# A change to a kernel

A Trainium2 kernel in raw Bass. Each change is traced through the code before it is run; then its result is given, and at the end why.

## The inputs

From the reference program:

~~~python
kernel_name = 'mk_flamingo_gated_d1_seqx_r4_2de49d'
~~~

The reference program's inputs, by name, type and shape:

~~~text
x: float32 [2, 1024, 256]
ctx_768: float32 [2, 64, 192]
mask_1x1xSxS2_bk0: bool [1, 1, 1024, 64]
g_xattn: float32 [1]
g_ffn: float32 [1]
L0_xattn_ln_gamma: float32 [256]
L0_xattn_ln_beta: float32 [256]
L0_xattn_Wq: float32 [256, 1024]
L0_xattn_Wkv: float32 [192, 2048]
L0_xattn_Wo: float32 [1024, 256]
L0_xattn_bo: float32 [256]
L0_ffn_gate_w: float32 [16, 256]
L0_ffn_w1: float32 [16, 256, 512]
L0_ffn_w2: float32 [16, 512, 256]
~~~

## The kernel

This version passes the check below. Parts that the changes do not touch are left out, as marked.

~~~python
from contextlib import ExitStack
import concourse.bass as bass
from concourse import mybir
F32 = mybir.dt.float32
F32R = mybir.dt.float32r
BF16 = mybir.dt.bfloat16
F16 = mybir.dt.float16
U32 = mybir.dt.uint32
I32 = mybir.dt.int32
U8 = mybir.dt.uint8
ALU = mybir.AluOpType
ACT = mybir.ActivationFunctionType
AX = mybir.AxisListType
P = 128
BATCH, SEQ, DIM = 2, 1024, 256
TOKENS = BATCH * SEQ
TILES = TOKENS // P
PER_BATCH = SEQ // P
DC = DIM // P
KEYS, CTX = 64, 192
HEADS, HDIM = 16, 64
INNER = HEADS * HDIM
HC = INNER // P
HK = HEADS * KEYS
HALF = HK // 2
EXPERTS, FF = 16, 512
FC = FF // P
CAPACITY = int(1.25 * TOKENS * 2 / EXPERTS)
SLOT_TILES = -(-CAPACITY // P)
SLOTS = [min(P, CAPACITY - P * j) for j in range(SLOT_TILES)]
# ... lines 31 to 33 left out
MASKED = 1e30
SCALE = HDIM ** -0.5
class Count:
    def __init__(self, engine, sem):
        self.engine, self.sem, self.base, self.k = engine, sem, 0, 0
    def done(self, instruction):
        self.k += 1
        instruction.then_inc(self.sem, 1)
        self.engine.wait_ge(self.sem, self.base + self.k)
    def mark(self, instruction):
        self.k += 1
        instruction.then_inc(self.sem, 1)
    def sync(self):
        wait(self.engine, self.sem, self.base + self.k)
    def carry(self, scratch, one):
        wait(self.engine, self.sem, self.base + self.k)
        self.k += 1
        self.engine.tensor_tensor(scratch[:, :], one[:, :], one[:, :], ALU.mult).then_inc(self.sem, 1)
# ... lines 52 to 60 left out
def wait(engine, sem, value):
    if not isinstance(value, int) or value > 0:
        engine.wait_ge(sem, value)
def build(nc, x, ctx_in, mask, g_xattn, g_ffn, ln_gamma, ln_beta, wq, wkv, wo, bo, gate_w, w1, w2, out):
    z2_rows = nc.dram_tensor("z2_rows", [TOKENS, DIM], F32, kind="Internal").ap()
    x_rows = x.rearrange("b (t p) d -> (b t) p d", p=P)
    x_load = x.rearrange("b (t p) d -> p (b t) d", p=P)
# ... lines 68 to 70 left out
    with ExitStack() as held:
        def sb(name, shape, dt=F32):
            return held.enter_context(nc.sbuf_tensor(name, shape, dt))
        def pb(name, shape, dt=F32):
            return held.enter_context(nc.psum_tensor(name, shape, dt))
        def sem(name):
            return held.enter_context(nc.semaphore(name))
        ctx_sb = sb("ctx_sb", [P, CTX])
        wkv_a = sb("wkv_a", [P, 2 * INNER])
        wkv_b = sb("wkv_b", [CTX - P, 2 * INNER])
        wq_sb = sb("wq_sb", [P, DC, INNER])
        wo_sb = sb("wo_sb", [P, HC, DIM])
        ctxT = sb("ctxT", [P, 2, P])
        wqT = sb("wqT", [P, HC, DIM])
        k_diag = sb("k_diag", [P, HC, BATCH, P])
        v_diag = sb("v_diag", [P, HC, BATCH, P])
        score_t = sb("score_t", [P, 2 * DC * BATCH * HK], F32R)
        value_t = sb("value_t", [P, 2 * BATCH * HC * DIM], F32R)
        n = DC * BATCH * HK
        score_w = [score_t[:, k * n:(k + 1) * n].rearrange("p (c b k) -> p c b k", c=DC, b=BATCH) for k in range(2)]
        value_w = [value_t[:, k * n:(k + 1) * n].rearrange("p (b c d) -> p b c d", b=BATCH, c=HC) for k in range(2)]
        ident = sb("ident", [P, P])
        ident_b = sb("ident_b", [P, P], BF16)
        before = sb("before", [P, P], BF16)
# ... lines 95 to 97 left out
        token1 = sb("token1", [P, TILES])
        spare = sb("spare", [P, COLS])
        zeros = sb("zeros", [P, DIM])
        power = sb("power", [P, TILES])
        eps_c = sb("eps_c", [P, 1])
        minus = sb("minus", [P, 1])
        pool_scratch = sb("pool_scratch", [P, 1])
# ... lines 105 to 115 stand in the diff
        seen_r = sb("seen_r", [P, PER_BATCH])
        nan_row = sb("nan_row", [P, PER_BATCH])
        x_all = sb("x_all", [P, TILES, DIM])
        stats1 = sb("stats1", [P, TILES, 6])
        mv1 = sb("mv1", [P, TILES, 2])
        ln_a = sb("ln_a", [P, TILES])
        ln_b = sb("ln_b", [P, TILES])
        ln_c = sb("ln_c", [P, TILES])
        ln_d = sb("ln_d", [P, TILES])
        ln_r = sb("ln_r", [P, TILES])
        ln_nb = sb("ln_nb", [P, TILES])
        z1 = sb("z1", [P, DIM])
        xn_full = sb("xn_full", [P, DC, P])
        xn = sb("xn", [P, 2, 2, DC, P], F32R)
        probs = sb("probs", [P, 2, HEADS, KEYS])
        row_low = sb("row_low", [P, HEADS])
        row_sum = sb("row_sum", [P, 2, HEADS])
# ... lines 133 to 139 stand in the diff
        l2 = sb("l2", [P, 2, 4])
        z2 = sb("z2", [P, 2, DIM])
        z2T = sb("z2T", [P, DC, P])
        gexp = sb("gexp", [P, 2, EXPERTS])
        gden = sb("gden", [P, 2, EXPERTS])
        prob = sb("prob", [P, 2, EXPERTS])
        prob0 = sb("prob0", [P, 2, EXPERTS])
# ... lines 147 to 154 left out
        both = sb("both", [P, 2, EXPERTS], BF16)
# ... lines 156 to 178 left out
        def w1_hl(p, k):
            return score_t[:, (4 * p + k) * 1024:(4 * p + k + 1) * 1024].rearrange("p (c f) -> p c f", c=DC)
# ... lines 181 to 185 left out
        def x_hl(p, k):
            n, at = DC * CAPACITY, 4 * FC * CAPACITY
            return value_t[:, at + (2 * p + k) * n:at + (2 * p + k + 1) * n].rearrange("p (c s) -> p c s", c=DC)
        ps_scores = pb("ps_scores", [P, 4, 512])
        ps_pT = pb("ps_pT", [P, 2, 512])
        ps_out = pb("ps_out", [P, 512])
        ps_misc = pb("ps_misc", [P, 512])
        ps_z2T = ps_scores[:, 3, 0:DIM]
        ps_zT = ps_misc[:, 0:DIM]
        ps_attn = ps_out[:, 0:DIM]
        ps_logits = ps_scores[:, 2, 0:32].rearrange("p (a e) -> p a e", a=2)
        ps_count = ps_scores[:, 2, 32:64].rearrange("p (a e) -> p a e", a=2)
        ps_table = ps_scores[:, 2, 64:64 + 3 * COLS]
        def near_end(e):
            return isinstance(e, int) and e >= EXPERTS - 2
        def y_bank(e, k):
            n = SLOTS[k]
            if k == 2:
                return ps_misc[0:n, 0:DIM]
# ... lines 205 to 213 stand in the diff
        z1_ready, z1_turned, xn_ready, xn_split = sem("z1_ready"), sem("z1_turned"), sem("xn_ready"), sem("xn_split")
        scored, centred, low_ready, exped0, exped1 = (sem(n) for n in ("scored", "centred", "low_ready", "exped0", "exped1"))
        norm_ready, normed = sem("norm_ready"), sem("normed")
        turned, p_high, p_low, attended = sem("turned"), sem("p_high"), sem("p_low"), sem("attended")
        xres_ready, x1_ready, stats2_ready, ln2_ready = (sem(n) for n in ("xres_ready", "x1_ready", "stats2_ready", "ln2_ready"))
        z2_ready, z2_turned, z2T_ready, logits, gated = (sem(n) for n in ("z2_ready", "z2_turned", "z2T_ready", "logits", "gated"))
        gated_read = sem("gated_read")
        x1_stored = [sem(f"x1_stored{k}") for k in range(2)]
        z2_stored = [sem(f"z2_stored{k}") for k in range(2)]
        chosen_ready, counted, counts_read, slots_ready, rows_placed, placed, tabled, table_added = (
            sem(n) for n in ("chosen_ready", "counted", "counts_read", "slots_ready", "rows_placed", "placed", "tabled", "table_added"))
        from_ready, to_ready, spare_stored = sem("from_ready"), sem("to_ready"), sem("spare_stored")
        dve_done, routing_done, pool_done = sem("dve_done"), sem("routing_done"), sem("pool_done")
        w_loaded = [sem(f"w_loaded{k}") for k in range(2)]
        w1_high, w1_low, w2_high, w2_low = (sem(n) for n in ("w1_high", "w1_low", "w2_high", "w2_low"))
        gathered = [[sem(f"gathered{p}_{k}") for k in range(SLOT_TILES)] for p in range(2)]
        added = [sem(f"added{k}") for k in range(2)]
# ... lines 231 to 246 stand in the diff
        FIRST, LAST = 4, 7
        PAIRS = TILES // 2
        STEPS_BEFORE = range(-2, 2 * FIRST)
        STEPS_AFTER = range(2 * LAST, TILES + 7)
        block = held.enter_context(nc.Block())
        def steps(engine, step, *counts, job=None, jobs_after=None):
            jobs_after = jobs_after or JOBS_AFTER
            for s in STEPS_BEFORE:
                step(s, s % 2, s // 2)
                if job:
                    for n in jobs_after.get(s, ()):
                        job(n, *JOBS[n])
# ... lines 259 to 268 left out
        def expert_steps(engine, step, count=None, per=0):
# ... lines 270 to 274 left out
                for j in range(2):
                    step(i * 2 + j, j, i)
            if count:
                count.leave(LAST_PAIR - 1)
            for e in range(2 * LAST_PAIR, EXPERTS):
                step(e, e % 2, e // 2)
# ... lines 281 to 301 stand in the diff
            for e in range(2):
                sp.dma_start(raw1[:, e], w1_load[e]).then_inc(w_loaded[e], 16)
                sp.dma_start(raw2[:, e], w2_load[e]).then_inc(w_loaded[e], 16)
            def step(s, j, i):
                t, p = s - 3, (j + 1) % 2
                if exists(t):
                    sp.wait_ge(x1_ready, t + 1)
                    sp.dma_start(out[bass.ds(t * P, P), :], x1[:, p]).then_inc(x1_stored[p], 16)
                t = s - 4
                if exists(t):
                    sp.wait_ge(z2_ready, t + 1)
                    sp.dma_start(z2_rows[bass.ds(t * P, P), :], z2[:, j]).then_inc(z2_stored[j], 16)
            steps(sp, step)
            def expert(e, j, i):
                if exists(e, EXPERTS - 2):
                    sp.wait_ge(w1_low, e + 1)
                    sp.dma_start(raw1[:, j], w1_load[bass.ds(e + 2, 1)].rearrange("e p c f -> (e p) c f")
                                 if not isinstance(e, int) else w1_load[e + 2]).then_inc(w_loaded[j], 16)
                    sp.wait_ge(w2_low, e + 1)
                    sp.dma_start(raw2[:, j], w2_load[bass.ds(e + 2, 1)].rearrange("e p c f -> (e p) c f")
                                 if not isinstance(e, int) else w2_load[e + 2]).then_inc(w_loaded[j], 16)
            expert_steps(sp, expert)
        @block.gpsimd
        def _(pool):
            done = Count(pool, pool_done)
            done.done(pool.memset(ident[:, :], 0.0))
            done.done(pool.affine_select(out=ident[:, :], in_=ident[:, :], compare_op=ALU.not_equal, fill=1.0,
                                         base=0, pattern=[[-1, P]], channel_multiplier=1))
            pool.tensor_copy(ident_b[:, :], ident[:, :]).then_inc(consts, 1)
            pool.memset(k_diag[:, :, :, :], 0.0).then_inc(diag0, 1)
            pool.memset(zeros[:, :], 0.0).then_inc(consts, 1)
# ... lines 333 to 335 left out
            pool.memset(v_diag[:, :, :, :], 0.0).then_inc(diag0, 1)
            pool.memset(ones_b[:, :], 1.0).then_inc(consts, 1)
            done.done(pool.memset(before[:, :], 1.0))
            pool.affine_select(out=before[:, :], in_=before[:, :], compare_op=ALU.is_gt, fill=0.0,
                               base=0, pattern=[[1, P]], channel_multiplier=-1).then_inc(consts, 1)
            pool.iota(iota_h[:, :], pattern=[[1, P]], base=0, channel_multiplier=0,
                      allow_small_or_imprecise_dtypes=True).then_inc(consts, 1)
            pool.iota(iota_f[:, :], pattern=[[1, EXPERTS]], base=0, channel_multiplier=0,
                      allow_small_or_imprecise_dtypes=True).then_inc(consts, 1)
            pool.iota(token1[:, :], pattern=[[P, TILES]], base=1, channel_multiplier=1,
                      allow_small_or_imprecise_dtypes=True).then_inc(consts, 1)
            pool.iota(spare[:, :], pattern=[[0, EXPERTS], [P, SLOT_TILES]], base=TOKENS + 1, channel_multiplier=1,
                      allow_small_or_imprecise_dtypes=True).then_inc(consts, 1)
            pool.memset(running[:, :], 0.0).then_inc(consts, 1)
            pool.memset(table[:, :, :], 0.0).then_inc(consts, 1)
            pool.wait_ge(consts, 10)
            def first_norms(a, b):
                pool.wait_ge(stats1_ready, b)
                mean, var = mv1[:, a:b, 0], mv1[:, a:b, 1]
                la, lb, lc, ld, half = (v[:, a:b] for v in (ln_a, ln_b, ln_c, ln_d, power))
                done.done(pool.tensor_scalar(la, var, EPS, None, ALU.add))
                done.done(pool.tensor_tensor(lb, la, half, ALU.pow))
                done.done(pool.tensor_tensor(lc, lb, lb, ALU.mult))
                done.done(pool.tensor_tensor(la, lc, var, ALU.mult))
                done.done(pool.tensor_scalar(lc, la, EPS, None, ALU.add))
                done.done(pool.tensor_tensor(ld, lc, half, ALU.pow))
                done.done(pool.tensor_tensor(ln_r[:, a:b], lb, ld, ALU.mult))
                done.done(pool.tensor_tensor(la, ln_r[:, a:b], mean, ALU.mult))
                pool.tensor_scalar(ln_nb[:, a:b], la, -1.0, None, ALU.mult).then_inc(ln1_ready, 1)
# ... lines 365 to 367 left out
            def step(s, j, i):
                r = i - 4
                if j == 0 and exists(r, PAIRS):
# ... lines 371 to 376 left out
                    pool.tensor_tensor(payload[:, :, :, :], at_c[:, :, None, :].to_broadcast([P, 4, 3, COLS]),
                                       vals[:, :, :, :].rearrange("p k q m -> p (k q) m")[:, :, :, None].to_broadcast([P, 4, 3, COLS]),
                                       ALU.mult).then_inc(placed, 1)
                if isinstance(s, int) and s == 0:
                    first_norms(*NORMS[1])
                t, p = s - 2, j
                if exists(t):
                    wait(pool, x1_ready, t - 1)
                    pool.tensor_tensor(xres[:, p], x_all[:, bass.ds(t, 1), :].rearrange("p a d -> p (a d)"),
                                       bo_row[:, :], ALU.add).then_inc(xres_ready, 1)
# ... lines 387 to 395 left out
                def normalise():
                    t, p = s - 1, (j + 1) % 2
                    if exists(t):
                        pool.wait_ge(norm_ready, t + 1)
                        pool.tensor_tensor(probs[:, p], probs[:, p], norm[:, p, :, None].to_broadcast([P, HEADS, KEYS]),
                                           ALU.mult).then_inc(normed, 1)
                if isinstance(s, int) and 1 <= s <= 2:
                    normalise()
# ... lines 404 to 412 stand in the diff
                    wait(pool, z2_ready, t - 1)
                    done.done(pool.tensor_tensor(l2[:, p, 0:1], mv2[:, p, 1:2], eps_c[:, :], ALU.add))
                    done.done(pool.tensor_tensor(l2[:, p, 1:2], l2[:, p, 0:1], power[:, 0:1], ALU.pow))
                    done.done(pool.tensor_tensor(l2[:, p, 2:3], l2[:, p, 1:2], mv2[:, p, 0:1], ALU.mult))
                    pool.tensor_tensor(l2[:, p, 3:4], l2[:, p, 2:3], minus[:, :], ALU.mult).then_inc(ln2_ready, 1)
            steps(pool, step, (done, 2 * 5 + 1))
            for k in range(2):
                pool.wait_ge(z2_stored[k], 16 * TILES // 2)
                pool.wait_ge(x1_stored[k], 16 * TILES // 2)
            pool.wait_ge(spare_stored, 16)
            pool.wait_ge(from_ready, 1)
            for e in range(-4, EXPERTS):
                j, i = e % 2, e // 2
                t = e + 4
                if exists(t, EXPERTS):
                    wait(pool, xg_turned, t - 1)
                    for k in range(SLOT_TILES):
                        at = t * SLOT_TILES + k
                        pool.indirect_dma_start(xg[0:SLOTS[k], j, k], None, z2_rows,
                                                bass.IndirectOffsetOnAxis(ap=rows_from[0:SLOTS[k], at:at + 1], axis=0)
                                                ).then_inc(gathered[j][k], 16)
                if exists(e, EXPERTS):
# ... lines 435 to 437 left out
                    for k in range(SLOT_TILES):
                        at = e * SLOT_TILES + k
                        if near_end(e) or k == 0:
                            pool.wait_ge(y_ready, SLOT_TILES * e + k + 1 if near_end(e) else SLOT_TILES * (e + 1))
                        pool.indirect_dma_start(out, bass.IndirectOffsetOnAxis(ap=rows_to[0:SLOTS[k], at:at + 1], axis=0),
                                                y[0:SLOTS[k], j, k], None, compute_op=ALU.add).then_inc(added[j], 16)
            for k in range(2):
# ... lines 445 to 461 stand in the diff
                    c, q = a // (HC // 2), a % (HC // 2)
                    for b in range(BATCH):
                        op = act.activation(score_w[0][:, c, b, 2 * q * P:(2 * q + 2) * P].rearrange("p (c k) -> p c k", c=2),
                                            bank.rearrange("p (c b k) -> p c b k", c=2, b=BATCH)[:, :, b], ACT.Copy)
                else:
                    b, q = a // (HC // 2), a % (HC // 2)
                    op = act.activation(value_w[0][:, b, 2 * q:2 * q + 2].rearrange("p c d -> p (c d)"), bank, ACT.Copy)
# ... lines 469 to 475 stand in the diff
                if exists(t):
                    for h in range(2):
                        act.wait_ge(turned, 2 * t + h + 1)
                        if h == 0:
                            wait(act, attended, t)
                        act.activation(pT[:, 0, 4 * h:4 * h + 4].rearrange("p c n -> p (c n)"), ps_pT[:, h],
                                       ACT.Copy).then_inc(p_high, 1)
                t = s + 1
                if exists(t):
                    act.wait_ge(z1_turned, t + 1)
                    wait(act, xn_split, t)
                    for c in range(DC):
                        op = act.activation(xn_full[:, c], ps_zT[:, c * P:(c + 1) * P], ACT.Identity,
                                            bias=beta[:, c:c + 1], scale=gamma[:, c:c + 1])
                    op.then_inc(xn_ready, 1)
                t, p = s - 4, j
                if exists(t):
                    act.wait_ge(ln2_ready, t + 1)
                    wait(act, z2_turned, t - 1)
                    if not isinstance(t, int) or t >= 2:
                        act.wait_ge(z2_stored[p], 16 * (i - 2))
                    act.activation(z2[:, p], x1[:, p], ACT.Identity, bias=l2[:, p, 3:4],
                                   scale=l2[:, p, 1:2]).then_inc(z2_ready, 1)
                t = s + 2
                if exists(t):
                    wait(act, z1_turned, t)
                    for n, (a, _) in enumerate(NORMS):
                        if isinstance(t, int) and t == a:
                            act.wait_ge(ln1_ready, n + 1)
                    act.activation(z1[:, :], x_all[:, bass.ds(t, 1), :].rearrange("p a d -> p (a d)"), ACT.Identity,
                                   bias=ln_nb[:, bass.ds(t, 1)], scale=ln_r[:, bass.ds(t, 1)]).then_inc(z1_ready, 1)
                t = s - 4
                if exists(t):
                    act.wait_ge(z2_turned, t + 1)
                    wait(act, logits, t)
                    act.activation(z2T[:, :, :].rearrange("p c n -> p (c n)"), ps_z2T, ACT.Copy).then_inc(z2T_ready, 1)
                t, p = s - 4, j
                if exists(t):
                    act.wait_ge(logits, t + 1)
                    wait(act, gated_read, t - 1)
                    act.activation(gexp[:, p], ps_logits[:, p], ACT.Exp, scale=-1.0).then_inc(gated, 1)
                t = s
                if exists(t):
                    act.wait_ge(centred, t + 1)
                    act.activation(probs[:, j, 0:8], probs[:, j, 0:8], ACT.Exp, scale=-1.0).then_inc(exped0, 1)
                t = s
                if exists(t):
                    act.wait_ge(low_ready, t + 1)
                    for n in range(8, HEADS):
                        at = (n - 8) * KEYS
# ... lines 526 to 529 left out
            act.wait_ge(gated, TILES)
            act.activation(act_scratch[:, :], minus[:, :], ACT.Gelu)
            def rows_high(t, j):
                if exists(t, EXPERTS):
                    act.wait_ge(xg_turned, t + 1)
                    act.activation(x_hl(j, 0), ps_pT[:, :, 0:CAPACITY], ACT.Copy).then_inc(x_high, 1)
            def expert(e, j, i):
                t, p = e + 1, (j + 1) % 2
                if exists(t, EXPERTS):
                    wait(act, y_made, SLOT_TILES * (t - 1))
                    act.activation(w2_hl(p, 0), raw2[:, p], ACT.Copy).then_inc(w2_high, 1)
                t = e + 2
                if exists(t, EXPERTS):
                    act.wait_ge(w_loaded[j], 32 * (i + 2))
                    wait(act, h_made, 2 * (t - 1))
                    if isinstance(t, int) and t < 2:
                        act.wait_ge(scored, 2 * TILES)
                    act.activation(w1_hl(j, 0), raw1[:, j], ACT.Copy).then_inc(w1_high, 1)
                if isinstance(e, int) and e == -1:
# ... lines 549 to 557 left out
                if not isinstance(e, int) or e >= 0:
                    rows_high(e + 2, j)
                if exists(e, EXPERTS):
                    wait(act, added[j], SLOT_TILES * 16 * i)
                    for k in range(SLOT_TILES):
                        act.wait_ge(y_made, SLOT_TILES * e + (2 if k == 0 and not near_end(e) else k + 1))
                        act.activation(y[0:SLOTS[k], j, k], y_bank(e, k), ACT.Copy,
                                       scale=slot_w[0:SLOTS[k], bass.ds(e * SLOT_TILES + k, 1)]).then_inc(y_ready, 1)
            expert_steps(act, expert)
        @block.vector
        def _(dve):
            done = Count(dve, dve_done)
            def job(n, kind, a):
                dve.wait_ge(filled, n + 1)
# ... lines 572 to 584 stand in the diff
                    dve.wait_ge(out_act, n + 1)
                    c, q = a // (HC // 2), a % (HC // 2)
                    for b in range(BATCH):
                        hi, lo = (score_w[k][:, c, b, 2 * q * P:(2 * q + 2) * P].rearrange("p (c k) -> p c k", c=2) for k in range(2))
                        op = dve.tensor_tensor(lo, bank.rearrange("p (c b k) -> p c b k", c=2, b=BATCH)[:, :, b],
                                               hi.bitcast(F32), ALU.subtract)
                else:
                    dve.wait_ge(out_act, n + 1)
                    b, q = a // (HC // 2), a % (HC // 2)
                    hi, lo = (value_w[k][:, b, 2 * q:2 * q + 2].rearrange("p c d -> p (c d)") for k in range(2))
                    op = dve.tensor_tensor(lo, bank, hi.bitcast(F32), ALU.subtract)
                op.then_inc(out_dve, 1)
            def stats(a, b):
                for m in range(a, b):
                    done.mark(dve.bn_stats(stats1[:, m], x_all[:, m]))
                done.sync()
# ... lines 601 to 627 stand in the diff
                dve.tensor_tensor(table[:, :, :].rearrange("p m c -> p (m c)"), table[:, :, :].rearrange("p m c -> p (m c)"),
                                  ps_table, ALU.add).then_inc(table_added, 1)
            def counts_of(r):
                dve.wait_ge(counted, r + 1)
                for k in range(2):
                    op = dve.tensor_tensor(rsel[:, k], chosen[:, k],
                                           ps_count[:, k, None, :].to_broadcast([P, 2, EXPERTS]), ALU.mult)
                op.then_inc(counts_read, 1)
            def step(s, j, i):
# ... lines 637 to 640 left out
                late = isinstance(s, int) and s >= TILES
# ... lines 642 to 705 left out
                if place:
                    link.sync()
                    link.mark(dve.scalar_tensor_tensor(over2[:, :, :], rank[:, :, :], float(2 * P), over1[:, :, :], ALU.is_ge, ALU.add))
                    link.mark(dve.scalar_tensor_tensor(slot_b[:, :, :], ef[:, :, :], float(SLOT_TILES), invalid[:, :, :], ALU.mult, ALU.add))
                if exists(t1):
                    done.sync()
                    dve.wait_ge(exped1, t1 + 1)
                    done.mark(dve.reciprocal(row_inv[:, :], row_sum[:, p1]))
                if not late:
                    low(1)
                if route:
                    link.sync()
                    link.mark(dve.tensor_scalar(ef[:, :, :], top_i[:, :, 0:2], 0.0, None, ALU.add))
                    link.mark(dve.scalar_tensor_tensor(den[:, :, :], top[:, :, 0:1], 1e-6, top[:, :, 1:2], ALU.add, ALU.add))
                if exists(t1):
                    nan = nan_row[:, t1 % PER_BATCH:t1 % PER_BATCH + 1] if isinstance(t1, int) else nan_row[:, bass.ds(t1 % PER_BATCH, 1)]
                    done.sync()
                    wait(dve, normed, t1 - 1)
# ... lines 724 to 730 stand in the diff
                    link.mark(dve.tensor_tensor(slot_c[:, :, :], slot_b[:, :, :], over2[:, :, :], ALU.add))
                if place and late:
                    place_columns()
                    place_rows()
                if route:
                    link.sync()
                    link.mark(dve.tensor_tensor(chosen[:, :, :, :].rearrange("p k q e -> p (k q) e"),
# ... lines 738 to 740 left out
                    link.mark(dve.reciprocal(rden[:, :, :], den[:, :, :]))
                t = s
                if exists(t):
                    src = [ps_scores[:, h].rearrange("p (n k) -> p n k", k=KEYS) for h in range(2)]
                    dve.wait_ge(scored, 2 * t + 1)
                    done.mark(dve.tensor_reduce(row_low[:, 0:8], src[0], AX.X, ALU.min))
                if route:
                    link.sync()
                    dve.tensor_tensor(both[:, :, :], chosen[:, :, 0], chosen[:, :, 1], ALU.add).then_inc(chosen_ready, 1)
                    wait(dve, placed, r)
                    link.mark(dve.tensor_tensor(vals[:, :, :, 1], top[:, :, 0:2], rden[:, :, :].to_broadcast([P, 2, 2]), ALU.mult))
                if exists(t):
                    done.sync()
                    wait(dve, turned, 2 * (t - 1))
                    dve.tensor_tensor(probs[:, j, 0:8], src[0], row_low[:, 0:8, None].to_broadcast([P, 8, KEYS]),
# ... lines 756 to 759 left out
                if exists(t):
                    dve.wait_ge(scored, 2 * t + 2)
                    dve.tensor_reduce(row_low[:, 8:HEADS], src[1], AX.X, ALU.min).then_inc(low_ready, 1)
# ... lines 763 to 785 left out
            dve.tensor_scalar(rows_from[:, :], token, -1.0, 0.0, ALU.add, ALU.max).then_inc(from_ready, 1)
# ... lines 787 to 789 left out
            dve.scalar_tensor_tensor(rows_to[:, :], token, -1.0, tab_b[:, :], ALU.add, ALU.add).then_inc(to_ready, 1)
# ... lines 791 to 794 left out
            def expert(e, j, i):
# ... lines 796 to 802 left out
                if isinstance(e, int) and e == -1:
# ... lines 804 to 813 left out
                if not isinstance(e, int) or e >= 0:
                    rows_low(e + 2, j)
            expert_steps(dve, expert)
        @block.tensor
        def _(pe):
            def job(n, kind, a):
                bank = bank_of(n)
                wait(pe, out_act, n - 3)
                wait(pe, out_dve, n - 3)
# ... lines 823 to 845 stand in the diff
                    for q in range(2):
                        for c in range(DC):
                            at = (2 * a + q) * P
                            op = pe.transpose(bank[:, (q * DC + c) * P:(q * DC + c + 1) * P], wq_sb[:, c, at:at + P], ident[:, :])
# ... lines 850 to 857 stand in the diff
                else:
# ... lines 859 to 872 stand in the diff
            def step(s, j, i):
                t = s - 2
                if exists(t):
                    if isinstance(t, int) and t == 0:
                        pe.wait_ge(out_act, N_JOBS)
                        pe.wait_ge(out_dve, N_JOBS)
                        pe.wait_ge(consts, 10)
                    pe.wait_ge(normed, t + 1)
                    for h in range(2):
                        wait(pe, p_low, 2 * (t - 1) + h + 1)
                        for c in range(4):
                            k = 8 * h + 2 * c
                            op = pe.transpose(ps_pT[:, h, c * P:(c + 1) * P],
                                              probs[:, j, k:k + 2].rearrange("p n k -> p (n k)"), ident[:, :])
# ... lines 887 to 890 left out
                def score(h):
                    t = s
                    if exists(t):
                        if isinstance(t, int) and t == 0:
                            pe.wait_ge(out_act, N_KEYS)
                            pe.wait_ge(out_dve, N_KEYS)
                            pe.wait_ge(mask_ready, 1)
# ... lines 898 to 902 left out
                        if isinstance(t, int):
                            m = mask_b[:, t % PER_BATCH:t % PER_BATCH + 1, :]
                        else:
                            m = mask_b[:, bass.ds(t % PER_BATCH, 1), :]
                        dst = ps_scores[:, h]
                        pe.matmul(dst.rearrange("p (n k) -> p n k", k=KEYS), ident_b[:, :], m.to_broadcast([P, 8, KEYS]),
                                  start=True, stop=False)
                        for c in range(DC):
                            for a, b in PARTS:
                                last = c == DC - 1 and (a, b) == PARTS[-1]
# ... lines 913 to 915 left out
                score(0)
                score(1)
                t, p = s - 4, j
                if exists(t):
                    pe.wait_ge(z2_ready, t + 1)
                    wait(pe, z2T_ready, t)
                    for c in range(DC):
                        op = pe.transpose(ps_z2T[:, c * P:(c + 1) * P], z2[:, p, c * P:(c + 1) * P], ident[:, :])
                    op.then_inc(z2_turned, 1)
                def router():
                    t = s - 4
                    if exists(t):
# ... lines 928 to 934 stand in the diff
                    wait(pe, x1_ready, t)
                    for c in range(HC):
                        if c % 4 == 0:
                            pe.wait_ge(p_low, 2 * t + c // 4 + 1)
                        if c == HC // 2:
                            router()
                        for a, b in PARTS:
                            mv = value_w[b][:, bass.ds(batch_of(t), 1), c].rearrange("p b d -> p (b d)")
                            op = pe.matmul(ps_attn, pT[:, a, c], mv, start=c == 0 and (a, b) == PARTS[0],
                                           stop=c == HC - 1 and (a, b) == PARTS[-1])
# ... lines 945 to 1046 left out
~~~

## The check

Each version is built for the chip and then run in the instruction-level simulator with its race detector on. The run must end, and the outputs must be finite and agree with the reference within bounds. A version can fail by a data race, a semaphore race, a deadlock, NaN or inf, wrong values, a read of memory that it has not written, or a refusal by the build. The simulator fills memory that was never written with NaN and refuses most reads of bytes that still belong to an earlier tile.

## Change 1, to the kernel above

~~~diff
--- before.py
+++ after.py
@@ -105,11 +105,11 @@
         act_scratch = sb("act_scratch", [P, 1])
         gates = sb("gates", [P, 2])
         tgates = sb("tgates", [P, 2])
-        gamma = sb("gamma", [P, DC])
-        beta = sb("beta", [P, DC])
         bo_row = sb("bo_row", [P, DIM])
-        gate_in = sb("gate_in", [EXPERTS, DIM])
-        gateT = sb("gateT", [P, DC, EXPERTS])
+        gate_in = sb("gate_in", [EXPERTS + 2 * DC, DIM])
+        small_t = sb("small_t", [P, DC * EXPERTS + 2 * DC])
+        gateT = [small_t[:, 0:EXPERTS], small_t[:, EXPERTS + 2 * DC:]]
+        gamma, beta = small_t[:, EXPERTS:EXPERTS + DC], small_t[:, EXPERTS + DC:EXPERTS + 2 * DC]
         mask8 = sb("mask8", [P, PER_BATCH, KEYS], U8)
         mask_b = sb("mask_b", [P, PER_BATCH, KEYS], BF16)
         seen = sb("seen", [P, PER_BATCH])
@@ -133,7 +133,9 @@
         row_inv = sb("row_inv", [P, HEADS])
         norm = sb("norm", [P, 2, HEADS])
         pT = sb("pT", [P, 2, HC, P], F32R)
+        kv_rows = probs[:, :, :, :].rearrange("p a n k -> p a (n k)")
         xres = sb("xres", [P, 2, DIM])
+        idle_rows = xres[:, 0].bitcast(BF16)
         x1 = sb("x1", [P, 2, DIM])
         stats2 = sb("stats2", [P, 6])
         mv2 = sb("mv2", [P, 2, 2])
@@ -205,9 +207,11 @@
             if near_end(e):
                 return ps_pT[0:n, k, 0:DIM] if e == EXPERTS - 2 else ps_scores[0:n, k, 0:DIM]
             return ps_out[0:n, k * DIM:(k + 1) * DIM]
-        ld_ctx, ld_wk, ld_wv, ld_wq, ld_wo = (sem(f"ld_{n}") for n in ("ctx", "wk", "wv", "wq", "wo"))
-        ld_x0, ld_x, ld_gate, ld_small, ld_mask = (sem(f"ld_{n}") for n in ("x0", "x", "gate", "small", "mask"))
-        consts, diag0 = sem("consts"), sem("diag0")
+        ld_ctx, ld_wv, ld_wq, ld_wo = (sem(f"ld_{n}") for n in ("ctx", "wv", "wq", "wo"))
+        ld_wk = [sem(f"ld_wk{n}") for n in range(2)]
+        ld_x = [sem(f"ld_x{n}") for n in range(3)]
+        ld_gate, ld_small, ld_mask = (sem(f"ld_{n}") for n in ("gate", "small", "mask"))
+        consts, diag0, idle_ready = sem("consts"), sem("diag0"), sem("idle_ready")
         filled, out_act, out_dve = sem("filled"), sem("out_act"), sem("out_dve")
         gates_ready, mask_ready = sem("gates_ready"), sem("mask_ready")
         stats1_ready, ln1_ready = sem("stats1_ready"), sem("ln1_ready")
@@ -231,16 +235,19 @@
         xg_turned, x_high, x_low = sem("xg_turned"), sem("x_high"), sem("x_low")
         h_made, h_act, h_high, h_low = sem("h_made"), sem("h_act"), sem("h_high"), sem("h_low")
         y_made, y_ready = sem("y_made"), sem("y_ready")
-        JOBS = [("ctx", 0)] + [("k", n) for n in range(2)] + [("q", n) for n in range(HC // 2)]
+        JOBS = [("ctx", 0)] + [("kr", n) for n in range(2)]
+        N_ROWS = len(JOBS)
+        JOBS += [("q", n) for n in range(HC // 2)] + [("kt", n) for n in range(2)] + [("vr", n) for n in range(2)]
+        JOBS += [("score", n) for n in range(2)] + [("vt", n) for n in range(2)]
         N_FIRST = len(JOBS)
-        JOBS += ([("score", n) for n in range(4)] + [("v", n) for n in range(2)] + [("score", n) for n in range(4, HC)])
+        JOBS += [("score", n) for n in range(2, HC)]
         N_KEYS = len(JOBS)
         JOBS += [("value", n) for n in range(HC)]
         N_JOBS = len(JOBS)
         JOB_OF = {job: n for n, job in enumerate(JOBS)}
         BANKS = [ps_scores[:, n] for n in range(4)], [ps_pT[:, 0], ps_pT[:, 1], ps_out[:, :], ps_scores[:, 3]]
         JOBS_AFTER = {-2: range(N_FIRST, N_FIRST + 2), -1: range(N_FIRST + 2, N_KEYS + 4), 0: range(N_KEYS + 4, N_JOBS)}
-        X_FIRST = 4
+        X_FIRST = 2
         NORMS = ((0, X_FIRST), (X_FIRST, TILES // 2), (TILES // 2, TILES))
         def bank_of(n):
             return BANKS[0][n % 4] if n < N_KEYS else BANKS[1][(n - N_KEYS) % 4]
@@ -281,21 +288,21 @@
         @block.sync
         def _(sp):
             sp.dma_start(ctx_sb[:, :], ctx_in.rearrange("b m c -> (b m) c")).then_inc(ld_ctx, 16)
-            sp.dma_start(wkv_a[:, 0:INNER], wkv[0:P, 0:INNER]).then_inc(ld_wk, 16)
-            sp.dma_start(wkv_b[:, 0:INNER], wkv[P:CTX, 0:INNER]).then_inc(ld_wk, 16)
-            sp.dma_start(x_all[:, 0:X_FIRST], x_load[:, 0:X_FIRST]).then_inc(ld_x0, 16)
+            for h in range(2):
+                at = h * INNER // 2
+                sp.dma_start(wkv_a[:, at:at + INNER // 2], wkv[0:P, at:at + INNER // 2]).then_inc(ld_wk[h], 16)
+                sp.dma_start(wkv_b[:, at:at + INNER // 2], wkv[P:CTX, at:at + INNER // 2]).then_inc(ld_wk[h], 16)
             sp.dma_start(wq_sb[:, :, :], wq.rearrange("(c p) n -> p c n", p=P)).then_inc(ld_wq, 16)
+            sp.dma_start(x_all[:, 0:X_FIRST], x_load[:, 0:X_FIRST]).then_inc(ld_x[0], 16)
+            sp.dma_start(wkv_a[:, INNER:], wkv[0:P, INNER:]).then_inc(ld_wv, 16)
+            sp.dma_start(wkv_b[:, INNER:], wkv[P:CTX, INNER:]).then_inc(ld_wv, 16)
+            sp.dma_start(x_all[:, X_FIRST:TILES // 2], x_load[:, X_FIRST:TILES // 2]).then_inc(ld_x[1], 16)
             sp.dma_start(mask8[:, :, :], mask_load).then_inc(ld_mask, 16)
-            with nc.allow_non_contiguous_dma(reason="two vectors of 256"):
-                sp.dma_start(gamma[:, :], ln_gamma.rearrange("(c p) -> p c", p=P)).then_inc(ld_small, 16)
-                sp.dma_start(beta[:, :], ln_beta.rearrange("(c p) -> p c", p=P)).then_inc(ld_small, 16)
             sp.dma_start(gates[:, 0:1], g_xattn.rearrange("(a n) -> a n", a=1).to_broadcast([P, 1])).then_inc(ld_small, 16)
             sp.dma_start(gates[:, 1:2], g_ffn.rearrange("(a n) -> a n", a=1).to_broadcast([P, 1])).then_inc(ld_small, 16)
             sp.dma_start(bo_row[:, :], bo.rearrange("(a n) -> a n", a=1).to_broadcast([P, DIM])).then_inc(ld_small, 16)
-            sp.dma_start(x_all[:, X_FIRST:], x_load[:, X_FIRST:]).then_inc(ld_x, 16)
-            sp.dma_start(wkv_a[:, INNER:], wkv[0:P, INNER:]).then_inc(ld_wv, 16)
-            sp.dma_start(wkv_b[:, INNER:], wkv[P:CTX, INNER:]).then_inc(ld_wv, 16)
             sp.dma_start(wo_sb[:, :, :], wo.rearrange("(c p) n -> p c n", p=P)).then_inc(ld_wo, 16)
+            sp.dma_start(x_all[:, TILES // 2:], x_load[:, TILES // 2:]).then_inc(ld_x[2], 16)
             sp.wait_ge(consts, 2)
             sp.dma_start(out[TOKENS:TOKENS + DUMMY, :].rearrange("(j p) d -> p j d", p=P),
                          zeros[:, None, :].to_broadcast([P, SLOT_TILES, DIM])).then_inc(spare_stored, 16)
@@ -404,9 +411,9 @@
                     split()
                 else:
                     split()
-                    if isinstance(s, int) and s == 0:
-                        first_norms(*NORMS[2])
                     normalise()
+                if isinstance(s, int) and s == 2:
+                    first_norms(*NORMS[2])
                 t, p = s - 3, (j + 1) % 2
                 if exists(t):
                     pool.wait_ge(stats2_ready, t + 1)
@@ -445,17 +452,22 @@
                 pool.wait_ge(added[k], SLOT_TILES * 16 * EXPERTS // 2)
         @block.scalar
         def _(act):
-            act.dma_start(gate_in[:, :], gate_w).then_inc(ld_gate, 16)
+            act.dma_start(gate_in[0:EXPERTS, :], gate_w).then_inc(ld_gate, 16)
+            act.dma_start(gate_in[EXPERTS:EXPERTS + DC, 0:P], ln_gamma.rearrange("(c p) -> c p", p=P)).then_inc(ld_gate, 16)
+            act.dma_start(gate_in[EXPERTS + DC:, 0:P], ln_beta.rearrange("(c p) -> c p", p=P)).then_inc(ld_gate, 16)
             def job(n, kind, a):
                 act.wait_ge(filled, n + 1)
                 bank = bank_of(n)
                 if kind == "ctx":
                     op = act.activation(ctxT[:, 0], bank[:, 0:P], ACT.Copy)
-                elif kind in "kv":
-                    act.wait_ge(diag0, 1 if kind == "k" else 2)
-                    to = (k_diag if kind == "k" else v_diag)[0:HDIM, 4 * a:4 * a + 4, :, 0:KEYS]
+                elif kind in ("kr", "vr"):
+                    at = a * INNER // 2
+                    op = act.activation(kv_rows[:, 0 if kind == "kr" else 1, at:at + DIM], bank[:, 0:DIM], ACT.Copy)
+                elif kind in ("kt", "vt"):
+                    act.wait_ge(diag0, 1 if kind == "kt" else 2)
+                    to = (k_diag if kind == "kt" else v_diag)[0:HDIM, 4 * a:4 * a + 4, :, 0:KEYS]
                     op = act.activation(to, bank[0:HDIM].rearrange("p (c b m) -> p c b m", c=4, b=BATCH), ACT.Copy,
-                                        scale=-SCALE if kind == "k" else 1.0)
+                                        scale=-SCALE if kind == "kt" else 1.0)
                 elif kind == "q":
                     op = act.activation(wqT[0:HDIM, 2 * a:2 * a + 2].rearrange("p c d -> p (c d)"), bank[0:HDIM], ACT.Copy)
                 elif kind == "score":
@@ -469,7 +481,7 @@
                 op.then_inc(out_act, 1)
             for n in range(N_FIRST):
                 job(n, *JOBS[n])
-            act.wait_ge(ld_small, 16 * 5)
+            act.wait_ge(ld_small, 16 * 3)
             act.activation(tgates[:, :], gates[:, :], ACT.Tanh).then_inc(gates_ready, 1)
             def step(s, j, i):
                 t = s - 2
@@ -572,13 +584,16 @@
                 bank = bank_of(n)
                 if kind == "ctx":
                     dve.wait_ge(out_act, 1)
-                    done.done(dve.tensor_copy(gateT[:, :, :], bank[:, 2 * P:2 * P + DC * EXPERTS].rearrange("p (c e) -> p c e", c=DC)))
+                    done.done(dve.tensor_copy(small_t[:, :], bank[:, 2 * P:2 * P + DC * EXPERTS + 2 * DC]))
                     op = dve.tensor_copy(ctxT[0:CTX - P, 1], bank[0:CTX - P, P:2 * P])
-                elif kind in "kv":
-                    dve.wait_ge(diag0, 1 if kind == "k" else 2)
-                    to = (k_diag if kind == "k" else v_diag)[HDIM:P, 4 * a:4 * a + 4, :, KEYS:P]
+                elif kind in ("kr", "vr"):
+                    at = a * INNER // 2 + DIM
+                    op = dve.tensor_copy(kv_rows[:, 0 if kind == "kr" else 1, at:at + DIM], bank[:, DIM:2 * DIM])
+                elif kind in ("kt", "vt"):
+                    dve.wait_ge(diag0, 1 if kind == "kt" else 2)
+                    to = (k_diag if kind == "kt" else v_diag)[HDIM:P, 4 * a:4 * a + 4, :, KEYS:P]
                     op = dve.tensor_scalar(to, bank[HDIM:P].rearrange("p (c b m) -> p c b m", c=4, b=BATCH),
-                                           -SCALE if kind == "k" else 1.0, None, ALU.mult)
+                                           -SCALE if kind == "kt" else 1.0, None, ALU.mult)
                 elif kind == "q":
                     op = dve.tensor_copy(wqT[HDIM:P, 2 * a:2 * a + 2].rearrange("p c d -> p (c d)"), bank[HDIM:P])
                 elif kind == "score":
@@ -601,27 +616,34 @@
                 for m in range(a, b):
                     dve.bn_aggr(mv1[:, m], stats1[:, m]).then_inc(stats1_ready, 1)
             def jobs_and_stats(n, kind, a):
-                m = X_FIRST + a + (HC if kind == "value" else 0)
-                with_stats = kind == "score" or kind == "value" and m < TILES
+                m = TILES // 2 + a
+                with_stats = kind == "value"
+                if with_stats and a == 0:
+                    seen_keys()
+                    dve.wait_ge(ld_x[2], 16)
                 if with_stats:
                     done.mark(dve.bn_stats(stats1[:, m], x_all[:, m]))
                 job(n, kind, a)
                 if with_stats:
                     done.sync()
                     dve.bn_aggr(mv1[:, m], stats1[:, m]).then_inc(stats1_ready, 1)
-            job(0, *JOBS[0])
-            dve.wait_ge(ld_x0, 16)
+            def seen_keys():
+                dve.wait_ge(ld_mask, 16)
+                done.done(dve.tensor_scalar(mask_b[:, :, :], mask8[:, :, :], -1.0, -MASKED, ALU.add, ALU.mult))
+                done.done(dve.tensor_reduce(seen[:, :], mask8[:, :, :], AX.X, ALU.max))
+                done.done(dve.reciprocal(seen_r[:, :], seen[:, :]))
+                dve.tensor_scalar(nan_row[:, :], seen_r[:, :], 0.0, None, ALU.mult).then_inc(mask_ready, 1)
+            dve.memset(xres[:, 0], 0.0).then_inc(idle_ready, 1)
+            for n in range(N_ROWS):
+                job(n, *JOBS[n])
+            dve.wait_ge(ld_x[0], 16)
             stats(0, X_FIRST)
-            for n in range(1, N_FIRST):
+            for n in range(N_ROWS, N_FIRST):
                 job(n, *JOBS[n])
+            dve.wait_ge(ld_x[1], 16)
+            stats(X_FIRST, TILES // 2)
             dve.wait_ge(consts, 10)
             dve.wait_ge(gates_ready, 1)
-            dve.wait_ge(ld_mask, 16)
-            done.done(dve.tensor_scalar(mask_b[:, :, :], mask8[:, :, :], -1.0, -MASKED, ALU.add, ALU.mult))
-            done.done(dve.tensor_reduce(seen[:, :], mask8[:, :, :], AX.X, ALU.max))
-            done.done(dve.reciprocal(seen_r[:, :], seen[:, :]))
-            dve.tensor_scalar(nan_row[:, :], seen_r[:, :], 0.0, None, ALU.mult).then_inc(mask_ready, 1)
-            dve.wait_ge(ld_x, 16)
             link = Count(dve, routing_done)
             def table_of(r):
                 dve.wait_ge(tabled, r + 1)
@@ -724,7 +746,7 @@
                     dve.tensor_scalar(norm[:, p1], row_inv[:, :], nan, None, ALU.add).then_inc(norm_ready, 1)
                 if isinstance(s, int) and s == 1:
                     for n in JOBS_AFTER[0]:
-                        job(n, *JOBS[n])
+                        jobs_and_stats(n, *JOBS[n])
                 if place:
                     link.sync()
                     link.mark(dve.scalar_tensor_tensor(slot_p[:, :, :], over2[:, :, :], -float(P), rank[:, :, :], ALU.mult, ALU.add))
@@ -823,23 +845,30 @@
                 if kind == "ctx":
                     pe.wait_ge(consts, 1)
                     pe.wait_ge(ld_ctx, 16)
-                    pe.wait_ge(ld_gate, 16)
+                    pe.wait_ge(ld_gate, 48)
                     pe.transpose(bank[:, 0:P], ctx_sb[:, 0:P], ident[:, :])
                     pe.transpose(bank[0:CTX - P, P:2 * P], ctx_sb[:, P:CTX], ident[:, :])
-                    for c in range(DC):
-                        op = pe.transpose(bank[:, 2 * P + c * EXPERTS:2 * P + (c + 1) * EXPERTS],
-                                          gate_in[:, c * P:(c + 1) * P], ident[0:EXPERTS, 0:EXPERTS])
-                elif kind in "kv":
-                    first = JOB_OF[(kind, 0)] == n
-                    if first:
-                        pe.wait_ge(ld_wk if kind == "k" else ld_wv, 32)
-                        if kind == "k":
-                            pe.wait_ge(out_act, 1)
-                            pe.wait_ge(out_dve, 1)
+                    rows = EXPERTS + 2 * DC
+                    pe.transpose(bank[:, 2 * P:2 * P + rows], gate_in[:, 0:P], ident[0:rows, 0:rows])
+                    op = pe.transpose(bank[:, 2 * P + rows:2 * P + rows + EXPERTS], gate_in[0:EXPERTS, P:2 * P],
+                                      ident[0:EXPERTS, 0:EXPERTS])
+                elif kind in ("kr", "vr"):
+                    if kind == "kr":
+                        pe.wait_ge(ld_wk[a], 32)
+                        pe.wait_ge(out_act, 1)
+                        pe.wait_ge(out_dve, 1)
+                    elif a == 0:
+                        pe.wait_ge(ld_wv, 32)
+                    at = (INNER if kind == "vr" else 0) + a * INNER // 2
+                    pe.matmul(bank, ctxT[:, 0], wkv_a[:, at:at + INNER // 2], start=True, stop=False)
+                    op = pe.matmul(bank, ctxT[0:CTX - P, 1], wkv_b[:, at:at + INNER // 2], start=False, stop=True)
+                elif kind in ("kt", "vt"):
+                    rows = "kr" if kind == "kt" else "vr"
+                    pe.wait_ge(out_act, JOB_OF[(rows, a)] + 1)
+                    pe.wait_ge(out_dve, JOB_OF[(rows, a)] + 1)
                     for q in range(4):
-                        at = (INNER if kind == "v" else 0) + (4 * a + q) * P
-                        pe.matmul(bank[:, q * P:(q + 1) * P], wkv_a[:, at:at + P], ctxT[:, 0], start=True, stop=False)
-                        op = pe.matmul(bank[:, q * P:(q + 1) * P], wkv_b[:, at:at + P], ctxT[0:CTX - P, 1], start=False, stop=True)
+                        at = (4 * a + q) * P
+                        op = pe.transpose(bank[:, q * P:(q + 1) * P], kv_rows[:, 0 if kind == "kt" else 1, at:at + P], ident[:, :])
                 elif kind == "q":
                     if a == 0:
                         pe.wait_ge(ld_wq, 16)
@@ -850,8 +879,8 @@
                 elif kind == "score":
                     c, q = a // (HC // 2), a % (HC // 2)
                     if a == 0:
-                        pe.wait_ge(out_act, JOB_OF[("score", 0)])
-                        pe.wait_ge(out_dve, JOB_OF[("score", 0)])
+                        pe.wait_ge(out_act, JOB_OF[("kt", 1)] + 1)
+                        pe.wait_ge(out_dve, JOB_OF[("kt", 1)] + 1)
                     for k in range(2):
                         op = pe.matmul(bank[:, k * 2 * P:(k + 1) * 2 * P], wqT[:, 2 * q + k, c * P:(c + 1) * P],
                                        k_diag[:, 2 * q + k].rearrange("p b m -> p (b m)"), start=True, stop=True)
@@ -859,14 +888,21 @@
                     b, q = a // (HC // 2), a % (HC // 2)
                     if a == 0:
                         pe.wait_ge(ld_wo, 16)
-                        pe.wait_ge(out_act, JOB_OF[("v", 1)] + 1)
-                        pe.wait_ge(out_dve, JOB_OF[("v", 1)] + 1)
+                        pe.wait_ge(out_act, JOB_OF[("vt", 1)] + 1)
+                        pe.wait_ge(out_dve, JOB_OF[("vt", 1)] + 1)
                     for k in range(2):
                         op = pe.matmul(bank[:, k * DIM:(k + 1) * DIM], v_diag[:, 2 * q + k, b], wo_sb[:, 2 * q + k],
                                        start=True, stop=True)
                 op.then_inc(filled, 1)
+            def keep_busy(n):
+                for _ in range(n):
+                    pe.matmul(ps_misc[:, :], idle_rows[:, 0:P], idle_rows, start=True, stop=True)
+            pe.wait_ge(idle_ready, 1)
+            keep_busy(5)
             for n in range(N_FIRST):
                 job(n, *JOBS[n])
+                if n in (0, N_ROWS - 1):
+                    keep_busy(5)
             PARTS = ((0, 0), (1, 0), (0, 1))
             def batch_of(t):
                 return t // PER_BATCH
@@ -928,7 +964,7 @@
                         pe.wait_ge(z2T_ready, t + 1)
                         wait(pe, gated, t)
                         for c in range(DC):
-                            op = pe.matmul(ps_logits[:, j], z2T[:, c], gateT[:, c], start=c == 0, stop=c == DC - 1)
+                            op = pe.matmul(ps_logits[:, j], z2T[:, c], gateT[c], start=c == 0, stop=c == DC - 1)
                         op.then_inc(logits, 1)
                 t = s - 2
                 if exists(t):
~~~

### Trace

1. The hunks, in order.
- `gamma`, `beta` and `gateT` become slices of `small_t` [128, 36]. `gate_in` becomes [20, 256].
- `kv_rows` is a view of `probs`; `idle_rows` is a bf16 view of `xres[:, 0]`.
- `ld_wk` becomes 2 semaphores and `ld_x` 3. `idle_ready` is new.
- `JOBS` is reordered with kinds kr, kt, vr, vt. `X_FIRST` goes from 4 to 2, which changes `NORMS`.
- The sync loads are reordered, and gamma/beta leave that queue.
- Pool runs `first_norms(*NORMS[2])` at s = 2.
- The scalar engine loads gate, gamma and beta, gets the new job kinds, and waits for `ld_small` 48.
- Vector gets the new kinds, `small_t`, `seen_keys`, stats on value jobs and the `xres` memset.
- PE gets the new jobs, `keep_busy` into `ps_misc`, and `gateT[c]`.

2. Small transposes. `gate_in` rows 0-15 hold the gate, 16-17 gamma and 18-19 beta, the last two in columns 0:128 only. The first transpose reads exactly `gate_in[:, 0:P]`, so every byte is loaded, and `pe.wait_ge(ld_gate, 48)` matches three DMAs. It fills bank columns 256:276. The second fills 276:292 from rows 0-15, columns 128:256. The copy takes 36 columns, 256:292. Chunk 0 lands at 0:16, gamma at 16:18, beta at 18:20 and chunk 1 at 20:36, which matches the slices.

3. Does the scalar engine read `gamma` before vector has written it? The `small_t` copy is under `done.done`, then `ctxT[.., 1]` raises `out_dve` to 1. PE waits for `out_dve` 1 in kr and later raises `z1_turned`, for which the scalar engine waits before `xn_full`. Ordered. PE's `gateT[c]` read has the same wait.

4. Job numbers: ctx 0, kr 1-2, q 3-6, kt 7-8, vr 9-10, score0-1 11-12, vt 13-14, so N_FIRST = 15. Then score2-7 are 15-20, N_KEYS = 21, values are 21-28 and N_JOBS = 29. PE waits for counts of n-3 before filling job n. Bank n%4 was last used by job n-4, whose completion is count n-3. Job 24 goes to `ps_scores[:, 3]`, last used by job 19, and waits for 21. Score step 0 waits for 21. Jobs 25-28 use banks released by 21-24. These reuses are ordered.

5. Mathematics of kr. `ctxT[:, 0]` is [128 ctx, 128 (b m)], and `wkv_a[:, at:at+512]` gives [128, 512] in one bank. The second matmul adds the last 64 rows, K = 64. The start/stop flags form one group. Then kt transposes columns (4a+q)*128, giving inner × (b m), the layout that the old matmul produced. The scale -SCALE stays. For v, `at` starts at INNER. kt0 waits for counts 2, kt1 for 3, vt0 for 10 and vt1 for 11. score0 waits for 9, which also covers the q jobs. value0 waits for 15, covering both vt jobs. The values agree.

6. Overlay on `probs`. The first step write to `probs` by vector or the scalar engine comes after that engine's vt jobs, each behind `filled`, which PE raises after its transposes have read `kv_rows`. Ordered. kr uses half 0 and vr half 1, so they do not meet.

7. Evacuation of kr and vr. The scalar engine waits `act.wait_ge(filled, n + 1)` and reads `bank[:, 0:DIM]`. Vector waits `dve.wait_ge(filled, n + 1)` and reads `bank[:, DIM:2 * DIM]`. For n = 1 both wait for `filled` 2 and both read `ps_scores[:, 1]`, a single 2 KiB bank, over all 128 partitions. Is there a wait between them? In the ctx branch vector has `dve.wait_ge(out_act, 1)`, although its two destinations share no bytes with the scalar engine's. q, kt and vt split at partition 64, so the engines are in different quadrants. score and value have `dve.wait_ge(out_act, n + 1)`. The kr/vr branch has neither. After ctx the scalar engine can be waiting for `filled` 2 while vector finishes `ctxT`; PE itself waits for `out_dve` 1 before filling job 1, so both engines are idle when `filled` reaches 2. Both then start together on 256 columns each. The Trainium skill's PSUM page says that two engines on one bank and quadrant collide, reads against reads and disjoint columns included. Finding: an unordered bank conflict in job 1, again in 2, 9 and 10.

8. Idle matmuls. `xres[:, 0]` is 256 fp32, so 512 bf16; 128 stationary and 512 moving columns fill one bank of `ps_misc`. The memset precedes `idle_ready`. Can pool overwrite `xres[:, 0]` at s = 2 while PE reads it? Pool at s = 1 has already waited for `norm_ready` 1, which follows `scored`, issued by PE after the last `keep_busy`. The Trainium skill's TensorE page says that matmuls complete in program order. Closed. `ps_misc` is next written by PE itself and read only after `z1_turned`.

9. Stats. The prologue raises `stats1_ready` to 2, then 8. Value a = 0..7 gives m = 8..15, reaching 16. The scalar engine at s = 0 (z1, t = 2) waits for `ln1_ready` 2. Pool computes it at the head of s = 0 from `stats1_ready` 8, which vector reaches in its prologue, so no cycle. Pool at s = 2 needs 16. Vector finishes jobs 25-28 in step 1, after `norm_ready` 1, and needs nothing from pool's s = 2. The scalar engine needs `ln1_ready` 3 only at t = 8, s = 6. Vector's general step call of the job function is in left-out lines; the old stats on score jobs are consistent with `jobs_and_stats` there.

10. `seen_keys` runs at job 21, before PE's score at s = 0 needs `mask_ready`. It waits only for `ld_mask`. `nan_row` is followed by `bn_stats` and a sync before its read in step 1. Closed.

11. Load counts. `ld_small` has gates twice and `bo_row`, 48, as waited for. Each `ld_wk[h]` receives 32, and `ld_wv` 32. The `bo_row` read by pool follows `gates_ready` through vector's `norm_ready`. Any further wait on these in left-out lines cannot be judged.

12. Weighing. Values, counts and the two overlays close. The one open item is the simultaneous scalar and vector read of one bank in kr/vr, met first at job 1, where both engines are released by the same `filled` increment. Whether the detector flags two reads is the remaining doubt; the existing ctx wait, which no shared bytes explain, points to yes. The forecast is a PSUM bank conflict.

Verdict before the run: it fails with a data race (chance of passing: 37 in 100).

### Result

The version failed with a data race.

~~~text
PsumBankConflict: PSUM bank conflict (core 0): Activation READ(ps_scores) and the earlier DVE READ(ps_scores) both use PSUM bank 1, partitions 0-31, and nothing orders them: the earlier instruction is DVE instruction #4 and engine Activation is only synchronized with DVE instructions through #3.
Prior Instruction I-1738 : DVE TensorCopy wait:S[filled]>=2 out=[dt.float32@probs_set+256:[[2048, 128], [1, 256]]] in=[dt.float32@ps_scores_set+768:[[2048, 128], [1, 256]]]  update:S[out_dve]++1
Current Instruction I-983 : ACT Activation wait:S[filled]>=2 out=[dt.float32@probs_set:[[2048, 128], [1, 256]]] in=[dt.float32@ps_scores_set+512:[[2048, 128], [1, 256]], 0, 1, 0] func=ActivationFunctionType.Copy  update:S[out_act]++1
~~~

## Trying a fix

Step 7 found this fault. The message's bank 1 is job 1, kr with a = 0: both reads wait only for `filled` 2. DVE instruction #4 is its `tensor_copy`; Activation is ordered through #3, the `ctxT` copy. The branch needs score's `out_act` wait; jobs 2, 9 and 10 share it.

~~~diff
--- before.py
+++ after.py
@@ -589,4 +589,5 @@
                 elif kind in ("kr", "vr"):
                     at = a * INNER // 2 + DIM
+                    dve.wait_ge(out_act, n + 1)
                     op = dve.tensor_copy(kv_rows[:, 0 if kind == "kr" else 1, at:at + DIM], bank[:, DIM:2 * DIM])
                 elif kind in ("kt", "vt"):
~~~

The scalar engine raises `out_act` once per job, so n + 1 means that its read of this bank has finished. Its kr and vr jobs wait only for `filled`, so no cycle arises. The other split jobs either use different quadrants or already wait. No space or count changes. What remains is a second fault hidden behind job 1, perhaps in the stats order or a left-out line; a pass is likely. Chance of passing: 86 in 100.

The patched version passed the check.

The pass confirms that the missing order in the kr/vr branch was the fault, and the check found no second one behind it; the patched version was not run on a chip. The wait cures it in jobs 1, 2, 9 and 10. A split at partition 64, as in the `q` branch, with `bank[0:HDIM]` and `bank[HDIM:P]` and `kv_rows` split the same way, would need no order between the two reads.

## Why change 1 failed

The deciding rule is on the Trainium skill's PSUM page: two engines on one bank × 32-partition quadrant collide, reads against reads and disjoint columns included. Before the change the k and v jobs split the bank by partition, `bank[0:HDIM]` and `bank[HDIM:P]`, so no quadrant was shared. The kr and vr jobs split it by column, and both reads wait only for `filled`.

A chip meets the fault if the reads overlap: the page measured ScalarE-read with VectorE-read raising `PSUM_COLLISION` on 20 of 20 executes, mostly with wrong data.

The trace in hindsight. Step 7 decided it, and the runs settle the doubt in step 12 whether two reads are flagged. The job numbers of step 4 and the counts of step 9 recount correctly.

One side claim is false. Step 10 says of `seen_keys` "It waits only for `ld_mask`"; it also waits three times through `done.done` on vector's own `dve_done`. That adds no other engine, so the conclusion stands.

Steps 9 and 11 leaned on left-out lines and said so; the `z1_turned` order in steps 3 and 8 and the `scored` order in step 8 also rest on increments not printed. The patched version supports their conclusions in the simulator only.

To carry over. When a change lets two different engines, such as scalar and vector, use one PSUM bank together, check that they use different 32-partition quadrants or that waits order them; separate columns do not help, even when both only read.
